# A change to a kernel

A Trainium2 kernel in raw Bass. Each change is traced through the code before it is run; then its result is given, and at the end why.

## The inputs

From the reference program:

~~~python
kernel_name = 'mk_decoder_postln_d2_seqx_r8_03e50f'
~~~

The reference program's inputs, by name, type and shape:

~~~text
x: float32 [128, 64, 128]
ctx_1024: float32 [128, 64, 128]
mask_Bx1xS2_if1: int32 [128, 1, 64]
L0_attn_Wq: float32 [128, 128]
L0_attn_Wk: float32 [128, 128]
L0_attn_Wv: float32 [256, 128]
L0_attn_Wg: float32 [256, 128]
L0_attn_Wgk1: float32 [32, 128]
L0_attn_Wgk2: float32 [128, 32]
L0_attn_bgk2: float32 [128]
L0_attn_Wout: float32 [128, 256]
L0_attn_rms_w: float32 [64]
L0_xattn_Wq: float32 [128, 128]
L0_xattn_bq: float32 [128]
L0_xattn_Wk: float32 [128, 128]
L0_xattn_bk: float32 [128]
L0_xattn_Wo: float32 [128, 128]
L0_xattn_bo: float32 [128]
L0_ffn_w_gate: float32 [512, 128]
L0_ffn_w_up: float32 [512, 128]
L0_ffn_w_down: float32 [128, 512]
L1_attn_W_attn: float32 [128, 384]
L1_attn_b_attn: float32 [384]
L1_attn_W_proj: float32 [128, 128]
L1_attn_b_proj: float32 [128]
L1_attn_temperature: float32 [1]
L1_xattn_Wq: float32 [128, 128]
L1_xattn_Wk: float32 [128, 128]
L1_xattn_Wv: float32 [128, 128]
L1_xattn_Wo: float32 [128, 128]
L1_ffn_base_w: float32 [128, 128]
L1_ffn_base_b: float32 [128]
L1_ffn_lora_A: float32 [128, 8]
L1_ffn_lora_B: float32 [8, 8, 128]
L1_ffn_router_w: float32 [8, 128]
L1_ffn_router_b: float32 [8]
~~~

## The kernel

This version passes the check below. Parts that the changes do not touch are left out, as marked.

~~~python
from contextlib import ExitStack
import numpy as np
import concourse.bass as bass
from concourse import mybir
SUBLAYERS = 6
NSEQ, SEQ, D = 128, 64, 128
P = 128
TILE = 2 * SEQ
NT = NSEQ * SEQ // TILE
G = 4
NG = NT // G
GW = G * TILE
H, HD = 16, 8
OH = H // 2
QH = H // 4
# ... lines 16 to 22 left out
LN_EPS = 1e-5
# ... lines 24 to 33 left out
X = mybir.AxisListType.X
# ... lines 35 to 84 left out
def back(g, p, t, k, groups=NG):
    over, t = (t - k) // G, (t - k) % G
    g, p = g + over, (p + over) % 2
    if not 0 <= g < groups:
        return None
    return g, p, t
class Part:
    def __init__(self, early=None, halves=(), lag=0, parts=2 * G, groups=NG, body=None, drain=None, prepare=None):
        self.early, self.halves, self.lag, self.parts = early, halves, lag, parts
        self.groups, self.body, self.drain, self.prepare = groups, body, drain, prepare or (lambda stage, g: None)
    def ahead(self, t):
        for n in range(t * self.parts // G, (t + 1) * self.parts // G):
            self.early(0, 0, n)
    def slot(self, n):
        for half in self.halves:
            half(n // G, n // G % 2, n % G)
# ... lines 101 to 108 left out
        before = slotted[i - 1] if i else None
        after = slotted[i + 1] if i + 1 < len(slotted) else mix
# ... lines 111 to 127 left out
    before = slotted[-1]
# ... lines 129 to 132 left out
class Counts:
# ... lines 134 to 136 left out
        self.last, self.base, self.adopted = {}, {}, {}
# ... lines 138 to 150 left out
    def await_tile(self, eng, name, g, t):
        self.wait(eng, name, g * G + (t + 1))
    def await_nth(self, eng, name, g, n, per):
        self.wait(eng, name, g * per + n)
# ... lines 155 to 157 left out
    def free_group(self, eng, name, g, per, turn=2):
        if not (isinstance(g, int) and g < turn):
            self.wait(eng, name, (g - turn) * per + per)
    def free_last(self, eng, name, g, t, k):
        if isinstance(g, int) and g * G + t < k:
            return
        self.wait(eng, name, g * G + (t + 1 - k))
# ... lines 165 to 182 left out
    b.dm, b.sm, b.sv, b.dm2, b.v1, b.v2, b.vv, b.shift = (
        sb(n, [P, G], F32) for n in ("dm", "sm", "sv", "dm2", "v1", "v2", "vv", "shift"))
    b.rstd = sb("rstd", [P, 2, G], F32)
    b.nshift = sb("nshift", [P, 2, G], F32)
NORM_SEMS = ("out_done", "h", "stats", "rstd", "norm")
NORM_OPS = 10
def vector_residual(nc, eng, sh, b, c, g, p, t, out_ps):
    c.await_tile(eng, "out_done", g, t)
    c.free_tile(eng, "norm", g, t)
    nc.vector.tensor_tensor(b.h[:, p, t, :], out_ps, tokens(sh, g, t, 1), ALU.add).then_inc(c["h"], 1)
    c.await_tile(eng, "h", g, t)
# ... lines 194 to 196 left out
def pool_moments(nc, eng, sh, b, c, g, p):
    st = b.stats[:, p, :, :]
    half = D // 2
    c.await_tile(eng, "stats", g, G - 1)
    nc.gpsimd.tensor_tensor(b.dm[:, :], st[:, :, 1], st[:, :, 4], ALU.subtract).then_inc(c["rstd"], 1)
    nc.gpsimd.tensor_tensor(b.sm[:, :], st[:, :, 1], st[:, :, 4], ALU.add).then_inc(c["rstd"], 1)
    nc.gpsimd.tensor_tensor(b.sv[:, :], st[:, :, 2], st[:, :, 5], ALU.add).then_inc(c["rstd"], 1)
    c.await_nth(eng, "rstd", g, 3, NORM_OPS)
    nc.gpsimd.tensor_tensor(b.dm2[:, :], b.dm[:, :], b.dm[:, :], ALU.mult).then_inc(c["rstd"], 1)
    nc.gpsimd.tensor_scalar(b.v1[:, :], b.sv[:, :], 1.0 / D, LN_EPS, ALU.mult, ALU.add).then_inc(c["rstd"], 1)
    c.await_nth(eng, "rstd", g, 4, NORM_OPS)
    nc.gpsimd.tensor_scalar(b.v2[:, :], b.dm2[:, :], half / 2.0 / D, 1.0, ALU.mult, ALU.mult).then_inc(c["rstd"], 1)
    c.await_nth(eng, "rstd", g, 6, NORM_OPS)
    nc.gpsimd.tensor_tensor(b.vv[:, :], b.v1[:, :], b.v2[:, :], ALU.add).then_inc(c["rstd"], 1)
    c.await_nth(eng, "rstd", g, 7, NORM_OPS)
    c.free_group(eng, "norm", g, G)
    nc.gpsimd.tensor_tensor(b.rstd[:, p, :], b.vv[:, :], sh.neg_half[:, :], ALU.pow).then_inc(c["rstd"], 1)
    c.await_nth(eng, "rstd", g, 8, NORM_OPS)
    nc.gpsimd.tensor_tensor(b.shift[:, :], b.sm[:, :], b.rstd[:, p, :], ALU.mult).then_inc(c["rstd"], 1)
    c.await_nth(eng, "rstd", g, 9, NORM_OPS)
    nc.gpsimd.tensor_scalar(b.nshift[:, p, :], b.shift[:, :], -0.5, 1.0, ALU.mult, ALU.mult).then_inc(c["rstd"], 1)
def scalar_normalise(nc, eng, sh, b, c, g, p, t):
    c.await_nth(eng, "rstd", g, NORM_OPS, NORM_OPS)
    nc.scalar.activation(tokens(sh, g, t, 1), b.h[:, p, t, :], ACT.Identity,
                         bias=b.nshift[:, p, t:t + 1], scale=b.rstd[:, p, t:t + 1]).then_inc(c["norm"], 1)
def quads(S):
    return S[:, :].rearrange("q (r n) -> q r n", n=512)[:, :, 0:QH * SEQ].rearrange("q r (j k) -> q r j k", k=SEQ)
def tensor_scores(nc, S, still, spread, start=True, stop=True):
# ... lines 225 to 231 left out
def pool_spread(nc, eng, c, spread, flat, heads):
    for j in range(QH):
        nc.gpsimd.tensor_scalar(spread[:, :, :, j, :].rearrange("q t s k -> q (t s) k"),
                                flat.rearrange("q (a k) -> q a k", k=SEQ), heads[:, j:j + 1], 1.0,
                                ALU.mult, ALU.mult).then_inc(c["spread"], 1)
def vector_softmax_in(nc, eng, c, S, mx, pe_in, g, t):
    pp = t % 2
    c.await_tile(eng, "scores", g, t)
    m = mx[:, pp, :].rearrange("q (r j) -> q r j", j=QH)
    nc.vector.tensor_reduce(m, quads(S), X, ALU.max).then_inc(c["mx"], 1)
    c.await_tile(eng, "mx", g, t)
    c.free_last(eng, "exp", g, t, 2)
    nc.vector.tensor_tensor(pe_in[:, pp, :].rearrange("q (r j k) -> q r j k", j=QH, k=SEQ), quads(S),
                            m.unsqueeze(3).to_broadcast([P, 4, QH, SEQ]), ALU.subtract).then_inc(c["sub"], 1)
# ... lines 246 to 248 left out
def attention_over_keys(nc, sh, ac, am, prev):
    with ExitStack() as ctx:
        b = Shared()
        def sb(name, shape, dt=F32):
            return ctx.enter_context(nc.sbuf_tensor(f"keys_{name}", shape, dt))
        def kept(name, shape, dt=F32):
            return sh.ctx.enter_context(nc.sbuf_tensor(f"keys_{name}", shape, dt, side="right"))
        def bank(name, n=1):
# ... lines 257 to 260 left out
        qscale = [kept(f"qscale_{kind}", [P, 1]) for kind in ("causal", "masked")]
# ... lines 262 to 273 left out
        kT, qT = sb("kT", [P, 2, GW]), sb("qT", [P, 2, GW])
        spread = sb("spread", [P, 2, G, 2, QH, SEQ])
        mx = sb("mx", [P, 2, H])
        pe_in = sb("pe_in", [P, 2, H * SEQ])
        pexp = sb("pexp", [P, 2, H * SEQ])
        pT = sb("pT", [P, 2, 8, P])
        rinv = sb("rinv", [P, 2, P])
        oT = sb("oT", [P, 2, P])
        assert nc.sbuf_base <= sh.early_end
        start_at(nc, ctx, "keys", sh.ffn_end)
        vz = sb("vz", [P, 2, G, 2, 4, 96])
        start_at(nc, ctx, "keys_f", max(nc.sbuf_base, sh.second_end))
        bias_left_f, bias_right_f = sb("bias_left_f", [P, TILE]), sb("bias_right_f", [P, H * SEQ])
        S = bank("S", 4)
# ... lines 288 to 304 left out
        c.last = {**{n: ("sub", 2 * NT) for n in range(4)}, 4: ("v", 4 * NG), 5: ("pT", 4 * NT),
                  6: ("h", 2 * NT), 7: ("h", 2 * NT)}
        stage.normed = lambda eng, g: eng.wait_ge(c["norm"], (g + 1) * G)
        @stage.on("sync")
        def _(sp):
            sp.wait_ge(c["prep"], PREP)
# ... lines 311 to 317 left out
                    c.free_tile(sp, "scores", g, G - 1)
# ... lines 319 to 322 left out
        def _(pool):
            def prepare(stage_, g):
                if stage_ == 2 and 4 <= g < 4 + 2 * G:
                    nc.gpsimd.memset(vz[:, (g - 4) // G, (g - 4) % G, :, :, :], 0.0).then_inc(c["zeros"], 1)
            def early(g, p, part):
# ... lines 328 to 333 left out
                    c.free_tile(pool, "scores", g, G - 1)
# ... lines 335 to 340 left out
            def slot(g, p, t):
# ... lines 342 to 345 left out
        def _(pe):
            def prepare(stage_, g):
                if stage_ == 0 and g == 0:
                    pe.wait_ge(c["weights"], NW)
                    pe.wait_ge(c["prep"], 2)
# ... lines 351 to 376 left out
            def early(g, p, part):
                causal = g < NG
                if g == 0 and part == 0:
                    pe.wait_ge(c["prep"], PREP)
# ... lines 381 to 388 left out
                if part == 6:
                    c.await_nth(pe, "qT", g, 1, 1)
# ... lines 391 to 398 left out
                    last.then_inc(c["v_done"], 1)
            def scores(g, p, t):
# ... lines 401 to 403 left out
                if t == 0:
                    c.await_nth(pe, "spread", g, QH, QH)
                    c.await_nth(pe, "qT", g, 1, 1)
# ... lines 407 to 422 left out
                last.then_inc(c["scores"], 1)
# ... lines 424 to 443 left out
            def turn(g, p, t, half):
                if g == 0 and t == 0 and half == 0:
                    prev.c.freed(pe, 5)
                if half == 0:
                    c.await_tile(pe, "exp", g, t)
# ... lines 449 to 456 left out
            def output(g, p, t):
                c.await_tile(pe, "oT", g, t)
# ... lines 459 to 474 left out
        def _(act):
# ... lines 476 to 484 left out
            def early(g, p, part):
                causal = g < NG
                if g == 0 and part == 0:
                    act.wait_ge(c["prep"], PREP)
# ... lines 489 to 493 left out
                if part == 4:
                    c.await_nth(act, "q_done", g, 1, 1)
                    c.free_tile(act, "scores", g, G - 1)
                    nc.scalar.activation(qT[:, p, :], E_[:, :], ACT.Identity, bias=bq[:, 0:1] if causal else 0.0,
                                         scale=qscale[0 if causal else 1][:, 0:1]).then_inc(c["qT"], 1)
                if part == 6:
                    c.await_nth(act, "v_done", g, 1, 1)
# ... lines 501 to 516 left out
            def second(g, p, t):
# ... lines 518 to 521 left out
                if n := back(g, p, t, 0, 2 * NG):
                    gg, _, tt = n
                    if gg == 0 and tt == 0:
                        nc.scalar.preload_act_table_set("exp_and_others")
                    c.await_tile(act, "sub", gg, tt)
                    c.free_last(act, "pT_done", 2 * gg, 2 * tt + 1, 4)
                    nc.scalar.activation(pexp[:, tt % 2, :], pe_in[:, tt % 2, :], ACT.Exp).then_inc(c["exp"], 1)
            return Part(early, (first, second), 7, groups=2 * NG)
        @stage.on("vector")
        def _(dve):
            def prepare(stage_, g):
                if stage_ == 0 and g == -1:
                    dve.wait_ge(c["weights"], NW)
                    nc.vector.memset(ones[:, :], 1.0).then_inc(c["rinv"], 1)
                    nc.vector.tensor_scalar(temp[:, :], temp[:, :], float(np.sqrt(8.0)), None, ALU.mult) \
                        .then_inc(c["rinv"], 1)
                    dve.wait_ge(c["rinv"], 2)
                    nc.vector.tensor_scalar(bv_all[:, :], ones[:, :], bv[:, 0:1], None, ALU.mult).then_inc(c["prep"], 1)
                    nc.vector.reciprocal(qscale[0][:, :], temp[:, :]).then_inc(c["prep"], 1)
                if stage_ == 0 and g == 0:
                    dve.wait_ge(c["bo"], 1)
                    nc.vector.tensor_tensor(bo[:, :], bo[:, :], OB[1][:, 2 * P:2 * P + D], ALU.add).then_inc(c["bo"], 1)
                if stage_ == 0 and g == 6:
                    nc.vector.tensor_copy(bias_left[:, :], bias_left_f[:, :]).then_inc(c["prep"], 1)
                    nc.vector.tensor_copy(bias_right[:, :], bias_right_f[:, :]).then_inc(c["prep"], 1)
                    dve.wait_ge(c["prep"], 2)
                    nc.vector.tensor_scalar(bq[:, :], bq[:, :], qscale[0][:, 0:1], None, ALU.mult).then_inc(c["prep"], 1)
                    nc.vector.memset(qscale[1][:, :], float(1 / np.sqrt(8.0))).then_inc(c["prep"], 1)
                    nc.vector.memset(mask_one[:, :], 1.0).then_inc(c["prep"], 1)
                    nc.vector.tensor_copy(mask_f[:, :], mask_i[:, :]).then_inc(c["prep"], 1)
                    dve.wait_ge(c["prep"], 8)
                    nc.vector.tensor_scalar(mask_b[:, :], mask_f[:, :], 0.0, NEG, ALU.is_equal, ALU.mult) \
                        .then_inc(c["prep"], 1)
            R0 = 2
            def weighted(g, p, t):
                o = OB[t % 2]
                c.await_tile(dve, "pv", g, t)
                c.free_last(dve, "oT", g, t, 2)
                nc.vector.reciprocal(rinv[:, t % 2, :], o[:, P:2 * P]).then_inc(c["rinv"], 1)
                dve.wait_ge(c["rinv"], g * G + (t + 1 + R0))
                c.free_last(dve, "out_done", g, t, 2)
                nc.vector.tensor_tensor(oT[:, t % 2, :], o[:, 0:P], rinv[:, t % 2, :], ALU.mult).then_inc(c["oT"], 1)
            def slot(g, p, t):
                if n := back(g, p, t, 3, 2 * NG):
                    weighted(*n)
                if n := back(g, p, t, 0, 2 * NG):
                    vector_softmax_in(nc, dve, c, S, mx, pe_in, n[0], n[2])
                if n := back(g, p, t, 3, 2 * NG):
                    gg, p2, tt = n
                    if tt == 0 and gg < NG:
                        c.await_nth(dve, "xr", gg, 1, 1)
                    vector_residual(nc, dve, sh, b, c, gg, p2, tt, OB[tt % 2][:, 2 * P:2 * P + D])
            return Part(lambda g, p, part: None, (lambda g, p, t: None, slot), 3, groups=2 * NG, prepare=prepare)
        return stage
# ... lines 576 to 581 stand in the diff
            return sh.ctx.enter_context(nc.sbuf_tensor(f"cross_{name}", shape, dt, side="right"))
        def bank(name, n=1):
            return ctx.enter_context(nc.psum_tensor(f"cross_{name}", [P, n * 512], F32))
        wq, wk, wo = (kept(n, [P, D]) for n in ("wq", "wk", "wo"))
        bq, bk, bo = kept("bq", [P, 1]), kept("bk", [P, 1]), kept("bo", [P, D])
        heads, qscale = kept("heads", [P, QH]), kept("qscale", [P, 1])
        cT = sh.cT
# ... lines 589 to 598 stand in the diff
        start_at(nc, ctx, "cross", sh.second_end)
        b.xT = sb("xT", [P, 2, GW])
        kT, qT = sb("kT", [P, 2, GW]), sb("qT", [P, 2, GW])
        vtok = sb("vtok", [P, 2, G, D])
        spread[0] = sb("spread0", [P, G, 2, QH, SEQ])
        S = bank("S", 4)
        E_ = bank("E")
        OB = bank("O", 2)
# ... lines 607 to 613 stand in the diff
                 (bq[:, :], a["bq"].rearrange("(n a) -> n a", a=1)), (bk[:, :], a["bk"].rearrange("(n a) -> n a", a=1)),
                 (bo[:, :], a["bo"].rearrange("(a n) -> a n", a=1).to_broadcast([P, D]))]
# ... lines 616 to 622 stand in the diff
            for g in range(NG):
                c.free_group(sp, "k_done", g, 1)
                sp.dma_start(cT[:, g % 2, :], a["ctx_T"][:, bass.ds(g * GW, GW)]).then_inc(c[f"ctx{g % 2}"], 16)
        @stage.on("gpsimd")
        def _(pool):
            def early(g, p, part):
                if g == 0 and part == 0:
                    pool.wait_ge(c["weights"], NW)
                if part == 2:
                    c.await_nth(pool, "qT", g, 1, 1)
                    c.free_tile(pool, "scores", g, G - 1)
                    pool_spread(nc, pool, c, spread[p][:, :, :, :, :], qT[:, p, :], heads)
                if part == 6:
                    x = tokens(sh, g).rearrange("q (t d) -> q t d", d=D)
                    c.await_nth(pool, "xT_done", g, 1, 1)
                    nc.gpsimd.tensor_tensor(x, x, bo[:, :].unsqueeze(1).to_broadcast([P, G, D]), ALU.add) \
                        .then_inc(c["xr"], 1)
            def scale_values(g, p, t):
                pp = t % 2
                c.await_tile(pool, "rinv", g, t)
# ... lines 643 to 646 left out
                c.free_last(pool, "pv", g, t, 2)
                nc.gpsimd.tensor_tensor(
                    vz[:, pp, :, :].rearrange("q r (j c) -> q (r j) c", c=40)[:, :, 0:HD],
                    vtok[:, p, t, :].rearrange("q (h c) -> q h c", c=HD),
                    rinv[:, pp, :].unsqueeze(2).to_broadcast([P, H, HD]), ALU.mult).then_inc(c["vz"], 1)
            def halve(g, p, t):
                if g == 0 and t == 0:
                    nc.gpsimd.memset(vz[:, :, :, :], 0.0).then_inc(c["zeros"], 1)
                if n := back(g, p, t, 2):
                    scale_values(*n)
                if n := back(g, p, t, 1):
# ... lines 658 to 666 stand in the diff
            return Part(early, (halve, rest), 3)
        @stage.on("tensor")
        def _(pe):
            def project(w, src, name):
                nc.tensor.matmul(E_[:, :], w[:, :], src, start=True, stop=True).then_inc(c[name], 1)
            def early(g, p, part):
                if g == 0 and part == 0:
                    pe.wait_ge(c["weights"], NW)
                    pe.wait_ge(c["prep"], PREP)
                    prev.c.freed(pe, 4)
                if part == 0:
                    c.free_group(pe, "v", g, 1, turn=1)
# ... lines 679 to 683 left out
                if part == 1:
                    c.await_nth(pe, "xT", g, 1, 1)
                    project(wq, b.xT[:, p, :], "q_done")
                if part == 3:
                    c.await_nth(pe, "qT", g, 1, 1)
                    pe.wait_ge(c[f"ctx{p}"], (g - p) * 8 + 16)
                    project(wk, cT[:, p, :], "k_done")
                if part == 5:
                    c.await_nth(pe, "kT", g, 1, 1)
                    for t in range(G):
                        last = nc.tensor.transpose(E_[:, t * TILE:(t + 1) * TILE], kT[:, p, t * TILE:(t + 1) * TILE],
                                                   sh.ident[:, :])
                    last.then_inc(c["v_done"], 1)
            def scores(g, p, t):
                if g == 0 and t == 0:
                    prev.c.freed(pe, 0, 1, 2, 3)
                if t == 0:
# ... lines 701 to 706 stand in the diff
                if g == 0 and t == 0:
                    prev.c.freed(pe, 5, 6)
                c.await_tile(pe, "vz", g, t)
                c.free_last(pe, "oT", g, t, 1)
                for j in range(QH):
                    for s in range(2):
                        rows = slice(s * SEQ, (s + 1) * SEQ)
                        for r in range(4):
                            last = nc.tensor.matmul(OB[32 * r:32 * r + 32, s * 512:s * 512 + SEQ],
                                                    vz[rows, t % 2, r, 32 * j:32 * j + 32],
                                                    pexp[rows, t, (4 * r + j) * SEQ:(4 * r + j + 1) * SEQ],
                                                    start=j == 0, stop=j == QH - 1)
                last.then_inc(c["pv"], 1)
            def output(g, p, t):
                if g == 0 and t == 0:
                    prev.c.freed(pe, 7)
                c.await_tile(pe, "oT", g, t)
                c.free_last(pe, "h", g, t, 1)
                nc.tensor.matmul(OUT[:, t * D:(t + 1) * D], oT[:, t % 2, :, :].rearrange("q s k -> q (s k)"), wo[:, :],
# ... lines 726 to 736 left out
        def _(act):
            def early(g, p, part):
                if g == 0 and part == 0:
                    act.wait_ge(c["prep"], PREP)
# ... lines 741 to 744 left out
                if part == 1:
                    c.await_nth(act, "q_done", g, 1, 1)
                    c.free_group(act, "spread", g, QH)
                    nc.scalar.activation(qT[:, p, :], E_[:, :], ACT.Identity, bias=bq[:, 0:1], scale=qscale[:, 0:1]) \
                        .then_inc(c["qT"], 1)
                if part == 3:
                    c.await_nth(act, "k_done", g, 1, 1)
                    c.free_tile(act, "scores", g, G - 1)
                    c.free_group(act, "v_done", g, 1)
                    nc.scalar.activation(kT[:, p, :], E_[:, :], ACT.Identity, bias=bk[:, 0:1]).then_inc(c["kT"], 1)
                if part == 5:
                    c.await_nth(act, "v_done", g, 1, 1)
                    c.free_tile(act, "vz", g, G - 1)
                    nc.scalar.activation(vtok[:, p, :, :].rearrange("q t d -> q (t d)"), E_[:, :], ACT.Copy) \
                        .then_inc(c["v"], 1)
            def first(g, p, t):
                if n := back(g, p, t, 3):
                    gg, _, tt = n
                    c.await_tile(act, "pv", gg, tt)
                    c.free_last(act, "out_done", gg, tt, 2)
                    nc.scalar.activation(oT[:, tt % 2, :, :],
                                         OB[:, :].rearrange("q (s n) -> q s n", n=512)[:, :, 0:SEQ], ACT.Copy) \
                        .then_inc(c["oT"], 1)
            def second(g, p, t):
                if n := back(g, p, t, 7):
# ... lines 770 to 799 stand in the diff
                        c.await_nth(dve, "xr", gg, 1, 1)
                    vector_residual(nc, dve, sh, b, c, gg, p2, tt, OUT[:, tt * D:(tt + 1) * D])
                if n := back(g, p, t, 1):
                    invert_sums(*n)
            return Part(lambda g, p, part: None, (lambda g, p, t: None, slot), 3, prepare=prepare)
        return stage
def live(g):
    return 0 <= g < NG
def gated_linear_attention(nc, sh, a):
    with ExitStack() as ctx:
        b = Shared()
        def sb(name, shape, dt=F32):
            return ctx.enter_context(nc.sbuf_tensor(f"gla_{name}", shape, dt))
        def bank(name, n=1):
# ... lines 814 to 820 left out
        bias, ones = sb("bias", [3, G, D], BF16), sb("ones", [3, P], BF16)
# ... lines 822 to 845 left out
        b.stats, b.mv = sb("stats", [P, 2, G, 6]), sb("mv", [P, 2, G, 2])
        b.ve, b.rstd, b.shift, b.nshift = (sb(n, [P, 2, G]) for n in ("ve", "rstd", "shift", "nshift"))
# ... lines 848 to 889 left out
        c.last = {**{n: ("at", 2 * NG * AT) for n in range(GH)}, 4: ("ex", NG * G), 5: ("yT", 2 * NG),
                  6: ("yT", 2 * NG), 7: ("h", 2 * NG)}
        stage.normed = lambda eng, g: eng.wait_ge(c["norm"], (g + 1) * G)
        @stage.on("gpsimd")
        def _(pool):
# ... lines 895 to 931 left out
            def norm_scales(g, p):
                c.await_nth(pool, "moments", g, G, G)
# ... lines 934 to 973 left out
            return Part(body=body, drain=drain)
        @stage.on("tensor")
        def _(pe):
# ... lines 977 to 998 left out
            def queries(g, p):
                c.await_nth(pe, "xT", g, 1, 1)
                free_pair(pe, "yT", g, 0, 1, 2)
                nc.tensor.matmul(EB[:, :], wq[:, :], b.xT[:, p, :], start=True, stop=True).then_inc(c["q_done"], 1)
            def keys(g, p):
                c.await_nth(pe, "qT", g, 1, 1)
# ... lines 1005 to 1139 left out
            return Part(body=body, drain=drain)
        @stage.on("scalar")
        def _(act):
# ... lines 1143 to 1150 left out
            def softplus(g):
# ... lines 1152 to 1155 left out
                nc.scalar.activation(ze[:, :], za[:, :], ACT.Exp, scale=-1.0).then_inc(c["ze"], 1)
                c.await_nth(act, "ze", g, 1, 1)
                nc.scalar.activation(zl[:, :], ze[:, :], ACT.Ln, bias=1.0).then_inc(c["zl"], 1)
            def queries(g, p):
                c.await_nth(act, "q_done", g, 1, 1)
                c.free_group(act, "gram", g, 2)
                nc.scalar.activation(qu[:, p, :, 0:SEQ], EB[:, :].rearrange("q (s k) -> q s k", k=SEQ), ACT.Copy) \
                    .then_inc(c["qT"], 1)
# ... lines 1164 to 1200 left out
            def inverse_roots(g):
# ... lines 1202 to 1204 left out
                nc.scalar.activation(r0[:, :], lns[:, :], ACT.Exp, scale=-0.5).then_inc(c["r_exp"], 1)
# ... lines 1206 to 1210 left out
            def normalise(g, p, t):
                c.await_nth(act, "rstd", g, 4, 4)
                nc.scalar.activation(tokens(sh, g, t, 1), b.h[:, p, t, :], ACT.Identity,
                                     bias=b.nshift[:, p, t:t + 1], scale=b.rstd[:, p, t:t + 1]).then_inc(c["norm"], 1)
# ... lines 1215 to 1275 left out
            return Part(body=body, drain=drain)
        @stage.on("vector")
        def _(dve):
# ... lines 1279 to 1281 left out
            nc.vector.tensor_scalar(wq[:, :], wq[:, :], float(GDK) ** -0.5, None, ALU.mult).then_inc(c["scaled"], 1)
            dve.wait_ge(c["split"], 1)
            nc.vector.tensor_tensor(rest1[:, :], b3[:, :], cut0[:, :], ALU.subtract).then_inc(c["split"], 1)
# ... lines 1285 to 1288 left out
            nc.vector.tensor_tensor(rest2[:, :], rest1[:, :], cut1[:, :], ALU.subtract).then_inc(c["split"], 1)
# ... lines 1290 to 1299 left out
            nc.vector.tensor_copy(bias[:, :, :], b3[:, :].unsqueeze(1).to_broadcast([3, G, D])).then_inc(c["split"], 1)
# ... lines 1301 to 1306 left out
            def upper(g, p, i):
                c.await_nth(dve, "ex", g, 2 * i + 2, G)
                c.await_nth(dve, "qT", g, 1, 1)
# ... lines 1310 to 1343 left out
            def mean_square(g, p):
                c.await_nth(dve, "ss", g, 2, 2)
                c.free_group(dve, "r", g, R, turn=1)
                nc.vector.tensor_scalar(sse[:, :], ss[:, p, :], 1.0 / GDV, LN_EPS, ALU.mult, ALU.add).then_inc(c["r"], 1)
            def refine_roots(g):
# ... lines 1349 to 1353 left out
                nc.vector.tensor_scalar(r3[:, :], r2[:, :], -0.5, 1.5, ALU.mult, ALU.add).then_inc(c["r"], 1)
# ... lines 1355 to 1375 left out
            def moments(g, p):
                c.await_nth(dve, "stats", g, G, G)
                c.free_group(dve, "rstd", g, 4)
                for t in range(G):
                    nc.vector.bn_aggr(b.mv[:, p, t, :], b.stats[:, p, t, :]).then_inc(c["moments"], 1)
# ... lines 1381 to 1419 left out
            return Part(body=body, drain=drain)
        return stage
def quantised_ffn(nc, sh, a, prev):
    with ExitStack() as ctx:
        b = Shared()
        def sb(name, shape, dt=F32):
            return ctx.enter_context(nc.sbuf_tensor(f"ffn_{name}", shape, dt))
        def kept(name, shape, dt=F32):
            return sh.ctx.enter_context(nc.sbuf_tensor(f"ffn_{name}", shape, dt, side="right"))
        def bank(name, dt=F32):
# ... lines 1430 to 1433 left out
        b.mv = sb("mv", [P, 2, G, 2])
        b.ve, b.rstd, b.shift, b.nshift = (sb(n, [P, 2, G]) for n in ("ve", "rstd", "shift", "nshift"))
# ... lines 1436 to 1468 left out
        c.last = {0: ("hh", NT), 1: ("hh", NT), 2: ("hh", NT), 3: ("hh", NT), 4: ("xqT", NG), 5: ("hqT", NT),
                  6: ("h", NT), 7: ("h", NT)}
        stage.normed = lambda eng, g: eng.wait_ge(c["norm"], g + 1)
        @stage.on("gpsimd")
        def _(pool):
            nc.gpsimd.memset(ones[:, :], 1.0).then_inc(c["ones"], 1)
            nc.gpsimd.memset(back_off[:, :], -HALF_OFFSET).then_inc(c["ones"], 1)
            def early(g, p, part):
                if g == 0 and part == 0:
                    pool.wait_ge(c["prep"], 1)
                if part == 0:
# ... lines 1480 to 1491 left out
                    nc.gpsimd.tensor_scalar(xr[:, p, :], xp[:, p, :], 1.0, ROUND_HALF, ALU.mult, ALU.add) \
# ... lines 1493 to 1498 left out
            def quantise_inner(g, p, t):
# ... lines 1500 to 1502 left out
                c.await_tile(pool, "hm", g, t)
                c.free_tile(pool, "inverse", g, t)
                nc.gpsimd.tensor_scalar(h3[:, p, s], hm[:, p, s], fl[:, p, s], 1 / 127.0, ALU.max, ALU.mult) \
                    .then_inc(c["hscale"], 1)
                c.await_tile(pool, "hscale", g, t)
                c.free_tile(pool, "h", g, t)
                nc.gpsimd.tensor_scalar(ho[:, p, s], h3[:, p, s], ud[:, p, s], 1.0, ALU.mult, ALU.mult) \
                    .then_inc(c["ho"], 1)
                c.await_tile(pool, "inverse", g, t)
                c.free_last(pool, "hqT_done", g, t, 2)
# ... lines 1513 to 1530 stand in the diff
                if (n := back(g, p, t, 3)) and n[2] == G - 1:
                    norm_scales(n[0], n[1])
            return Part(early, (slot,), 3, parts=G)
        @stage.on("tensor")
        def _(pe):
            def prepare(stage_, g):
                if stage_ == 0 and g == -1:
# ... lines 1538 to 1542 left out
            def early(g, p, part):
                if g == 0 and part == 0:
                    pe.wait_ge(c["prep"], 1)
                if g == 0 and part == 2:
                    prev.c.freed(pe, 4)
                if part == 2:
                    c.await_nth(pe, "xr", g, 1, 1)
                    c.free_group(pe, "xqT", g, 1, turn=1)
# ... lines 1551 to 1554 left out
            def slot(g, p, t):
                if n := back(g, p, t, 2):
                    gg, _, tt = n
                    if gg == 0 and tt == 0:
                        prev.c.freed(pe, 5, 6, 7)
                    c.await_tile(pe, "hr", gg, tt)
# ... lines 1561 to 1565 left out
                if n := back(g, p, t, 0):
                    gg, pp, tt = n
                    if gg == 0 and tt == 0:
                        prev.c.freed(pe, 0, 1, 2, 3)
                    c.await_nth(pe, "xqT", gg, 1, 1)
                    c.free_last(pe, "hh", gg, tt, 2)
                    x = xqT[:, pp, tt * TILE:(tt + 1) * TILE]
                    nc.tensor.matmul(GB[tt % 2][:, :], x, wi[0][:, :], start=True, stop=True).then_inc(c["gu"], 1)
                    nc.tensor.matmul(UB[tt % 2][:, :], x, wi[1][:, :], start=True, stop=True).then_inc(c["gu"], 1)
                if n := back(g, p, t, 2):
                    gg, _, tt = n
                    c.await_tile(pe, "hqT", gg, tt)
                    c.free_last(pe, "h", gg, tt, 2)
# ... lines 1579 to 1582 left out
            return Part(early, (slot,), 2, parts=G, prepare=prepare)
        @stage.on("scalar")
        def _(act):
            def early(g, p, part):
                if g == 0 and part == 0:
                    act.wait_ge(c["ones"], 2)
                if part == 2:
                    c.await_nth(act, "xqT_done", g, 1, 1)
                    c.free_group(act, "gu", g, 2 * G)
# ... lines 1592 to 1598 stand in the diff
                last.then_inc(c["norm"], 1)
            def slot(g, p, t):
                if n := back(g, p, t, 2):
                    gg, _, tt = n
                    c.await_tile(act, "hqT_done", gg, tt)
                    c.free_last(act, "out_done", gg, tt, 2)
                    nc.scalar.activation(hqT[:, tt % 2, :], HT[:, 0:INNER], ACT.Identity, bias=back_off[:, 0:1]) \
                        .then_inc(c["hqT"], 1)
                if n := back(g, p, t, 0):
                    gg, pp, tt = n
                    if gg == 0 and tt == 0:
                        nc.scalar.preload_act_table_set("silu_and_others")
                    if tt == 0:
                        c.await_nth(act, "gs", gg, 1, 1)
                    c.await_nth(act, "gu", 2 * gg, 2 * tt + 1, G)
                    c.free_last(act, "hh", gg, tt, 2)
                    nc.scalar.activation(sg[:, tt % 2, :], GB[tt % 2][:, :], ACT.Silu,
                                         scale=gs[:, pp, tt:tt + 1]).then_inc(c["sg"], 1)
                if (n := back(g, p, t, 4)) and n[2] == G - 1:
# ... lines 1618 to 1620 left out
        def _(dve):
            def prepare(stage_, g):
# ... lines 1623 to 1631 left out
                if stage_ == 0 and g == 4:
# ... lines 1633 to 1648 left out
                    last.then_inc(c["prep"], 1)
            def early(g, p, part):
# ... lines 1651 to 1663 left out
            def gate_up(g, p, t):
                c.await_tile(dve, "sg", g, t)
# ... lines 1666 to 1669 left out
            def largest(g, p, t):
                c.await_tile(dve, "hh", g, t)
                c.free_tile(dve, "hscale", g, t)
                nc.vector.tensor_reduce(hm[:, p, t:t + 1], hh[:, t % 2, :], X, ALU.max, apply_absolute_value=True) \
                    .then_inc(c["hm"], 1)
            def scale_inner(g, p, t):
                s = slice(t, t + 1)
                c.await_tile(dve, "hscale", g, t)
                c.free_tile(dve, "hr", g, t)
                nc.vector.reciprocal(hs[:, p, s], h3[:, p, s]).then_inc(c["inverse"], 1)
            def residual(g, p, t):
                c.await_tile(dve, "out_done", g, t)
                c.await_tile(dve, "ho", g, t)
                if t == 0:
                    c.free_group(dve, "norm", g, 1)
                nc.vector.scalar_tensor_tensor(b.h[:, p, t, :], OUT[t % 2][:, t * D:(t + 1) * D],
                                               ho[:, p, t:t + 1], tokens(sh, g, t, 1), ALU.mult, ALU.add) \
                    .then_inc(c["h"], 1)
            def stats(g, p, t):
                c.await_tile(dve, "h", g, t)
# ... lines 1690 to 1703 stand in the diff
                if cur:
# ... lines 1705 to 1711 stand in the diff
        b = Shared()
        def sb(name, shape, dt=F32):
            return ctx.enter_context(nc.sbuf_tensor(f"mix_{name}", shape, dt))
        def kept(name, shape, dt=F32):
            return sh.ctx.enter_context(nc.sbuf_tensor(f"mix_{name}", shape, dt, side="right"))
        def bank(name, n=1):
            return ctx.enter_context(nc.psum_tensor(f"mix_{name}", [P, n * 512], F32))
# ... lines 1719 to 1722 left out
        b.stats, b.mv = sb("stats", [P, 2, G, 6]), sb("mv", [P, 2, G, 2])
        b.ve, b.rstd, b.shift, b.nshift = (sb(n, [P, 2, G]) for n in ("ve", "rstd", "shift", "nshift"))
# ... lines 1725 to 1728 left out
        bias, ones = kept("bias", [3, 2, D], BF16), kept("ones", [3, P], BF16)
        small_bias = kept("small_bias", [3, G, W], BF16)
        mx, esum, rm = (sb(n, [P, G]) for n in ("mx", "esum", "rm"))
# ... lines 1732 to 1760 left out
        def _(pool):
            nc.gpsimd.memset(ones[:, :], 1.0).then_inc(c["zeros"], 1)
            nc.gpsimd.memset(small_bias[:, :, :], 0.0).then_inc(c["zeros"], 1)
            def norm_scales(g, p):
                c.await_nth(pool, "moments", g, G, G)
# ... lines 1766 to 1782 left out
        def _(pe):
# ... lines 1784 to 1845 left out
        def _(act):
# ... lines 1847 to 1850 left out
            def exponentials(g):
                c.await_nth(act, "lg", g, 1, 1)
                nc.scalar.activation(ee[:, :, :], lg[:, :, :], ACT.Exp).then_inc(c["ee"], 1)
# ... lines 1854 to 1858 left out
            def normalise(g, p):
                c.await_nth(act, "rstd", g, 4, 4)
                for t in range(G):
                    nc.scalar.activation(tokens(sh, g, t, 1), b.h[:, p, t, :], ACT.Identity,
                                         bias=b.nshift[:, p, t:t + 1], scale=b.rstd[:, p, t:t + 1]).then_inc(c["norm"], 1)
# ... lines 1864 to 1874 left out
        def _(dve):
            def prepare(stage_, g):
                if stage_ == 0 and g == 8:
# ... lines 1878 to 1881 left out
                    nc.vector.tensor_tensor(rest1[:, :], b3[:, :], cut0[:, :], ALU.subtract).then_inc(c["split"], 1)
# ... lines 1883 to 1885 left out
                    nc.vector.tensor_tensor(rest2[:, :], rest1[:, :], cut1[:, :], ALU.subtract).then_inc(c["split"], 1)
# ... lines 1887 to 1897 left out
                    nc.vector.tensor_copy(bias[:, :, :], b3[:, 0:D].unsqueeze(1).to_broadcast([3, 2, D])).then_inc(c["split"], 1)
                    nc.vector.tensor_copy(small_bias[:, :, 0:E], b3[:, D:].unsqueeze(1).to_broadcast([3, G, E])) \
                        .then_inc(c["split"], 1)
            def logits(g):
                c.await_nth(dve, "small", g, 1, 1)
                x = logits_of(g)[:, :, 0:E]
                nc.vector.tensor_reduce(mx[:, :], x, X, ALU.max).then_inc(c["mx"], 1)
                c.await_nth(dve, "mx", g, 1, 1)
                nc.vector.tensor_tensor(lg[:, :, :], x, mx[:, :].unsqueeze(2).to_broadcast([P, G, E]), ALU.subtract) \
                    .then_inc(c["lg"], 1)
            def gates(g, p):
                c.await_nth(dve, "ee", g, 1, 1)
                nc.vector.tensor_reduce(esum[:, :], ee[:, :, :], X, ALU.add).then_inc(c["route"], 1)
# ... lines 1911 to 1917 left out
                nc.vector.tensor_tensor(
                    outer[:, p, :, :].rearrange("q j (e r) -> q j e r", r=R),
                    logits_of(g)[:, :, E:].unsqueeze(2).to_broadcast([P, G, E, R]),
                    gt[:, :, :].unsqueeze(3).to_broadcast([P, G, E, R]), ALU.mult).then_inc(c["outer"], 1)
# ... lines 1922 to 1932 left out
            def moments(g, p):
                c.await_nth(dve, "stats", g, G, G)
                free(dve, "rstd", g, 4, 2)
                for t in range(G):
                    nc.vector.bn_aggr(b.mv[:, p, t, :], b.stats[:, p, t, :]).then_inc(c["moments"], 1)
# ... lines 1938 to 1948 left out
def decoder(nc, d, out):
    sh = Shared()
    sh.dram, sh.counts = d, []
    with ExitStack() as ctx:
# ... lines 1953 to 1968 left out
        w, bias = d["L1_attn_W_attn"], d["L1_attn_b_attn"]
# ... lines 1970 to 1983 left out
        with nc.Block() as block:
            @block.sync
            def _(sp):
# ... lines 1987 to 2006 left out
            def _(pool):
# ... lines 2008 to 2010 left out
            def _(pe):
                sequence([stage.programs["tensor"](pe) for stage in stages])
            @block.scalar
            def _(act):
                sequence([stage.programs["scalar"](act) for stage in stages])
            @block.vector
            def _(dve):
# ... lines 2018 to 2052 left out
~~~

## The check

Each version is built for the chip and then run in the instruction-level simulator with its race detector on. The run must end, and the outputs must be finite and agree with the reference within bounds. A version can fail by a data race, a semaphore race, a deadlock, NaN or inf, wrong values, a read of memory that it has not written, or a refusal by the build. The simulator fills memory that was never written with NaN and refuses most reads of bytes that still belong to an earlier tile.

## Change 1, to the kernel above

~~~diff
--- before.py
+++ after.py
@@ -576,6 +576,7 @@
 def attention_over_queries(nc, sh, a, prev):
     with ExitStack() as ctx:
         b = Shared()
+        LEFT = QH - 1
         def sb(name, shape, dt=F32):
             return ctx.enter_context(nc.sbuf_tensor(f"cross_{name}", shape, dt))
         def kept(name, shape, dt=F32):
@@ -589,10 +590,10 @@
         norm_buffers(sb, b)
         spread = [None, sb("spread1", [P, G, 2, QH, SEQ])]
         vz = sb("vz", [P, 2, 4, 160])
-        mx = sb("mx", [P, 2, H])
-        pe_in = sb("pe_in", [P, 2, H * SEQ])
+        least = sb("least", [P, 2, H])
+        pe_in = sb("pe_in", [P, 2, 4, LEFT, SEQ])
         pexp = sb("pexp", [P, 4, H * SEQ])
-        pairs = sb("pairs", [P, 2, H * SEQ // 2])
+        pairs = sb("pairs", [P, 2, 4, LEFT, SEQ // 2])
         sums, rinv = sb("sums", [P, 2, H]), sb("rinv", [P, 2, H])
         oT = sb("oT", [P, 2, 2, SEQ])
         assert nc.sbuf_base <= sh.early_end
@@ -607,7 +608,7 @@
         OUT = bank("OUT")
         c = Counts(sh, nc, "cross")
         c.new(*NORM_SEMS, "weights", "zeros", "prep", "ctx0", "ctx1", "xr", "xT_done", "xT", "k_done", "kT",
-              "q_done", "qT", "spread", "v_done", "v", "scores", "mx", "sub", "exp", "paired", "sums", "rinv", "vz",
+              "q_done", "qT", "spread", "v_done", "v", "scores", "mx", "sub", "direct", "exp", "paired", "sums", "rinv", "vz",
               "pv", "oT")
         loads = [(wq[:, :], a["wq"]), (wk[:, :], a["wk"]), (wo[:, :], a["wo"]),
                  (heads[:, :], sh.dram["quad_heads"]),
@@ -616,7 +617,7 @@
         NW = 16 * len(loads)
         PREP, ZEROS = 2, 1
         stage = Stage(sh, c, loads)
-        c.last = {**{n: ("sub", NT) for n in range(4)}, 4: ("v", NG), 5: ("oT", NT), 6: ("oT", NT), 7: ("h", NT)}
+        c.last = {**{n: ("exp", NT) for n in range(4)}, 4: ("v", NG), 5: ("oT", NT), 6: ("oT", NT), 7: ("h", NT)}
         stage.normed = lambda eng, g: eng.wait_ge(c["norm"], (g + 1) * G)
         @stage.on("sync")
         def _(sp):
@@ -658,9 +659,9 @@
                     gg, _, tt = n
                     c.await_tile(pool, "exp", gg, tt)
                     c.free_last(pool, "sums", gg, tt, 2)
-                    ev = pexp[:, tt, :].rearrange("q (h f k) -> q h f k", h=H, f=2)
-                    nc.gpsimd.tensor_tensor(pairs[:, tt % 2, :].rearrange("q (h k) -> q h k", h=H),
-                                            ev[:, :, 0, :], ev[:, :, 1, :], ALU.add).then_inc(c["paired"], 1)
+                    ev = pexp[:, tt, :].rearrange("q (r j k) -> q r j k", r=4, j=QH)[:, :, 0:LEFT, :]
+                    nc.gpsimd.tensor_tensor(pairs[:, tt % 2, :, :, :], ev[:, :, :, 0:SEQ // 2], ev[:, :, :, SEQ // 2:],
+                                            ALU.add).then_inc(c["paired"], 1)
             def rest(g, p, t):
                 if (n := back(g, p, t, 3)) and n[2] == G - 1:
                     pool_moments(nc, pool, sh, b, c, n[0], n[1])
@@ -701,6 +702,7 @@
                     c.await_nth(pe, "spread", g, QH, QH)
                     c.await_nth(pe, "kT", g, 1, 1)
                 c.free_last(pe, "sub", g, t, 1)
+                c.free_last(pe, "direct", g, t, 1)
                 tensor_scores(nc, S, kT[:, p, t * TILE:(t + 1) * TILE], spread[p][:, t, :, :, :]) \
                     .then_inc(c["scores"], 1)
             def weigh(g, p, t):
@@ -770,30 +772,51 @@
                     scalar_normalise(nc, act, sh, b, c, *n)
                 if n := back(g, p, t, 0):
                     gg, _, tt = n
-                    c.await_tile(act, "sub", gg, tt)
+                    c.await_tile(act, "mx", gg, tt)
                     c.free_last(act, "pv", gg, tt, 4)
                     c.free_last(act, "paired", gg, tt, 4)
-                    nc.scalar.activation(pexp[:, tt, :], pe_in[:, tt % 2, :], ACT.Exp).then_inc(c["exp"], 1)
+                    c.free_last(act, "rinv", gg, tt, 2)
+                    for r in range(4):
+                        for j in range(LEFT, QH):
+                            h = QH * r + j
+                            last = nc.scalar.activation(pexp[:, tt, h * SEQ:(h + 1) * SEQ], quads(S)[:, r, j, :], ACT.Exp,
+                                                        bias=least[:, tt % 2, h:h + 1], scale=-1.0,
+                                                        accum_out=sums[:, tt % 2, h:h + 1])
+                    last.then_inc(c["direct"], 1)
+                    c.await_tile(act, "sub", gg, tt)
+                    nc.scalar.activation(pexp[:, tt, :].rearrange("q (r j k) -> q r j k", r=4, j=QH)[:, :, 0:LEFT, :],
+                                         pe_in[:, tt % 2, :, :, :], ACT.Exp, scale=-1.0).then_inc(c["exp"], 1)
             return Part(early, (first, second), 7)
         @stage.on("vector")
         def _(dve):
             def prepare(stage_, g):
                 if stage_ == 0 and g == 6:
                     dve.wait_ge(c["weights"], NW)
-                    nc.vector.memset(qscale[:, :], float(1 / np.sqrt(8.0))).then_inc(c["prep"], 1)
+                    nc.vector.memset(qscale[:, :], float(-1 / np.sqrt(8.0))).then_inc(c["prep"], 1)
                     dve.wait_ge(c["prep"], 1)
                     nc.vector.tensor_scalar(bq[:, :], bq[:, :], qscale[:, 0:1], None, ALU.mult).then_inc(c["prep"], 1)
             def invert_sums(g, p, t):
                 pp = t % 2
                 c.await_tile(dve, "paired", g, t)
-                nc.vector.tensor_reduce(sums[:, pp, :], pairs[:, pp, :].rearrange("q (h k) -> q h k", h=H),
-                                        X, ALU.add).then_inc(c["sums"], 1)
+                nc.vector.tensor_reduce(sums[:, pp, :].rearrange("q (r j) -> q r j", j=QH)[:, :, 0:LEFT],
+                                        pairs[:, pp, :, :, :], X, ALU.add).then_inc(c["sums"], 1)
                 c.await_tile(dve, "sums", g, t)
+                c.await_tile(dve, "direct", g, t)
                 c.free_last(dve, "vz", g, t, 2)
                 nc.vector.reciprocal(rinv[:, pp, :], sums[:, pp, :]).then_inc(c["rinv"], 1)
             def slot(g, p, t):
                 if n := back(g, p, t, 0):
-                    vector_softmax_in(nc, dve, c, S, mx, pe_in, n[0], n[2])
+                    gg, _, tt = n
+                    pp = tt % 2
+                    c.await_tile(dve, "scores", gg, tt)
+                    c.free_last(dve, "direct", gg, tt, 2)
+                    m = least[:, pp, :].rearrange("q (r j) -> q r j", j=QH)
+                    nc.vector.tensor_reduce(m, quads(S), X, ALU.min).then_inc(c["mx"], 1)
+                    c.await_tile(dve, "mx", gg, tt)
+                    c.free_last(dve, "exp", gg, tt, 2)
+                    nc.vector.tensor_tensor(pe_in[:, pp, :, :, :], quads(S)[:, :, 0:LEFT, :],
+                                            m[:, :, 0:LEFT].unsqueeze(3).to_broadcast([P, 4, LEFT, SEQ]), ALU.subtract) \
+                        .then_inc(c["sub"], 1)
                 if n := back(g, p, t, 3):
                     gg, p2, tt = n
                     if tt == 0:
@@ -1513,18 +1536,9 @@
                 nc.gpsimd.tensor_scalar(hr[:, t % 2, :], hh[:, t % 2, :], hs[:, p, t:t + 1], ROUND_HALF,
                                         ALU.mult, ALU.add).then_inc(c["hr"], 1)
             def norm_scales(g, p):
-                c.await_nth(pool, "moments", g, G, G)
+                c.await_nth(pool, "rstd", g, 1, 3)
                 c.free_group(pool, "norm", g, 1)
-                nc.gpsimd.tensor_scalar(b.ve[:, p, :], b.mv[:, p, :, 1], 1.0, LN_EPS, ALU.mult, ALU.add) \
-                    .then_inc(c["rstd"], 1)
-                c.await_nth(pool, "rstd", g, 1, 4)
                 nc.gpsimd.tensor_tensor(b.rstd[:, p, :], b.ve[:, p, :], sh.neg_half[:, :], ALU.pow).then_inc(c["rstd"], 1)
-                c.await_nth(pool, "rstd", g, 2, 4)
-                nc.gpsimd.tensor_tensor(b.shift[:, p, :], b.mv[:, p, :, 0], b.rstd[:, p, :], ALU.mult) \
-                    .then_inc(c["rstd"], 1)
-                c.await_nth(pool, "rstd", g, 3, 4)
-                nc.gpsimd.tensor_scalar(b.nshift[:, p, :], b.shift[:, p, :], -1.0, 1.0, ALU.mult, ALU.mult) \
-                    .then_inc(c["rstd"], 1)
             def slot(g, p, t):
                 if n := back(g, p, t, 1):
                     quantise_inner(*n)
@@ -1592,7 +1606,7 @@
                     nc.scalar.activation(xqT[:, p, :], XT[:, 0:GW], ACT.Identity, bias=back_off[:, 0:1]) \
                         .then_inc(c["xqT"], 1)
             def normalise(g, p):
-                c.await_nth(act, "rstd", g, 4, 4)
+                c.await_nth(act, "rstd", g, 3, 3)
                 for t in range(G):
                     last = nc.scalar.activation(tokens(sh, g, t, 1), b.h[:, p, t, :], ACT.Identity,
                                                 bias=b.nshift[:, p, t:t + 1], scale=b.rstd[:, p, t:t + 1])
@@ -1690,14 +1704,22 @@
                 nc.vector.bn_stats(b.stats[:, p, t, :], b.h[:, p, t, :]).then_inc(c["stats"], 1)
             def moments(g, p):
                 c.await_tile(dve, "stats", g, G - 1)
-                c.free_group(dve, "rstd", g, 4)
+                c.free_group(dve, "rstd", g, 3)
                 for t in range(G):
                     nc.vector.bn_aggr(b.mv[:, p, t, :], b.stats[:, p, t, :]).then_inc(c["moments"], 1)
+                c.await_nth(dve, "moments", g, G, G)
+                nc.vector.tensor_scalar(b.ve[:, p, :], b.mv[:, p, :, 1], LN_EPS, None, ALU.add).then_inc(c["rstd"], 1)
+            def shift(g, p):
+                c.await_nth(dve, "rstd", g, 2, 3)
+                nc.vector.scalar_tensor_tensor(b.nshift[:, p, :], b.mv[:, p, :, 0], -1.0, b.rstd[:, p, :],
+                                               ALU.mult, ALU.mult).then_inc(c["rstd"], 1)
             def slot(g, p, t):
                 cur, out = back(g, p, t, 1), back(g, p, t, 3)
                 if cur:
                     gate_up(*cur)
                     largest(*cur)
+                if (n := back(g, p, t, 4)) and n[2] == G - 1:
+                    shift(n[0], n[1])
                 if out:
                     residual(*out)
                     stats(*out)
@@ -1705,7 +1727,7 @@
                     scale_inner(*cur)
                 if out and out[2] == G - 1:
                     moments(out[0], out[1])
-            return Part(early, (slot,), 3, parts=G, prepare=prepare)
+            return Part(early, (slot,), 4, parts=G, prepare=prepare)
         return stage
 def lora_mixture(nc, sh, a, prev):
     with ExitStack() as ctx:
~~~

### Trace

1. Hunks in order.
- 576: adds `LEFT = QH - 1` = 3.
- 589: `mx` becomes `least`; `pe_in` shrinks to [P,2,4,3,64], `pairs` to [P,2,4,3,32].
- 607: new semaphore `direct`.
- 616: `c.last` frees PSUM banks 0-3 (`S`) on `exp` instead of `sub`.
- 658: GpSimd pairs only heads j=0..2 of each quad.
- 701: TensorE `scores` also waits on `direct`.
- 770: ScalarE waits on `mx`, runs four Exp activations that read `quads(S)` from PSUM with `accum_out` into `sums`, increments `direct`, then waits on `sub` and exponentiates `pe_in`. VectorE: `qscale` negated, min in place of max, subtract over three heads, `invert_sums` waits on `direct`.
- 1513, 1592, 1690, 1705: FFN `rstd` count goes from 4 to 3 per group; `ve` and `nshift` move to VectorE; VectorE lag 3 becomes 4.

2. Shapes and first writes. H=16, QH=4, so `range(LEFT, QH)` is j=3 only and h = 3, 7, 11, 15. `least[:, pp, :]` is written whole by the min reduce before `mx` increments, and ScalarE's bias read follows `c.await_tile(act, "mx", gg, tt)`. `pexp[:, tt, :]` gets heads 3, 7, 11, 15 from the direct activations and the other twelve from the final Exp, so all 1024 columns are written. `sums` gets four columns from `accum_out` and twelve from the VectorE reduce. The buffers only shrink, so `assert nc.sbuf_base <= sh.early_end` still holds.

3. Arithmetic. With `qscale` = -1/sqrt(8) and `bq` multiplied by it, `qT` is negated and S = -scores. Then min(S) = -max(scores). The direct path computes exp(-S + min S) = exp(score - max). The other path computes `pe_in` = S - min S and Exp with `scale=-1.0`, the same quantity. The printed `tensor_scores` call adds no mask, so both paths agree with the earlier version. Whether `accum_out` starts from zero on each activation: the Trainium skill does not say.

4. PSUM layout of `S`. `S = bank("S", 4)` is [128, 2048] fp32. `quads(S)` splits it by `n=512` into r = 0..3 and keeps columns 0:256 of each. So bank r holds heads j=0..3 at columns 0-63, 64-127, 128-191, 192-255, on all 128 partitions. ScalarE's `quads(S)[:, r, 3, :]` reads bank r, columns 192-255. VectorE's `quads(S)[:, :, 0:LEFT, :]` reads banks 0-3, columns 0-191. The columns are disjoint, the banks and quadrants are the same.

5. Are those two reads ordered? Tile g=0, t=0.
- VectorE: waits `scores` >= 1, runs the reduce, `mx` becomes 1. It then passes `c.await_tile(dve, "mx", gg, tt)`; `c.free_last(dve, "exp", gg, tt, 2)` returns at once since 0 < 2; `c.free_last(dve, "direct", gg, tt, 2)` was skipped likewise. The subtract issues, reading all four banks.
- ScalarE: `c.await_tile(act, "mx", gg, tt)` needs `mx` >= 1. The `pv`, `paired` and `rinv` waits are skipped for tile 0. The four direct activations issue, reading banks 0, 1, 2, 3.
- `c.await_tile(act, "sub", gg, tt)` stands after `last.then_inc(c["direct"], 1)`, so it does not hold those four back.
Both engines are released by the same increment of `mx`, and neither waits for the other.

6. Middle and last tiles. For g=5, t=2 (tile 22): VectorE waits `direct` >= 21 (tiles 0-20 done) and `exp` >= 21, both about tile 20. ScalarE waits `mx` >= 23, `pv` and `paired` >= 19, `rinv` >= 21. VectorE issues `invert_sums` for tile 21 after the subtract of tile 22 in the same slot, but `rinv` >= 21 is met by tile 20's reciprocal, issued a slot earlier. So no chain links tile 22's subtract to tile 22's direct activations. Tile 63 has the same form: `mx` >= 64, `rinv` >= 62, `direct` >= 62. The gap is present on all 64 tiles.

7. Does read against read count? The Trainium skill, page "PSUM — Partial Sum Buffer", states that any two different engines on one bank and quadrant at once raise `PSUM_COLLISION`, ScalarE read with VectorE read included, whether or not the columns overlap, and that colliding readers mostly get wrong data. It tells authors to guard by bank and quadrant, not address. Before the change only VectorE read `S` in this stage. Now two engines read the same banks unordered: a PSUM bank conflict.

8. TensorE overwrite of `S`. For tile n, `c.free_last(pe, "sub", g, t, 1)` and `c.free_last(pe, "direct", g, t, 1)` need both counts >= n, so both readers of tile n-1 are finished. `direct` rides on the last of four activations only; the same page gives ScalarE's queue as strict FIFO, which fixes issue order and does not by itself state completion order. That is at most a weaker doubt than step 7. The handover on `("exp", NT)` follows `sub` through ScalarE's wait and comes behind the direct activations on the same queue.

9. `sums` and `least` reuse. ScalarE writes `sums[:, tt % 2, h]` after `rinv` of tile n-2, the reciprocal that read that slot. The reciprocal of tile n waits on `sums` and `direct` of tile n. `least` slot pp is rewritten after `direct` of tile n-2. These close on the quoted waits.

10. Deadlock in the cross stage? ScalarE tile n needs `mx` n and `rinv` n-2. VectorE slot n needs `direct` n-2, `exp` n-2 and, in `invert_sums` of n-1, `paired` and `direct` of n-1. TensorE tile n needs `direct` n-1. Every dependence points to an earlier tile or an earlier step of the same tile; the printed waits form no cycle.

11. FFN counts. Group 0: `moments` writes `ve`, `rstd` = 1; GpSimd waits 1, writes `b.rstd`, = 2; `shift` waits 2, = 3; `normalise` waits 3. Group 1 waits 4, 5, 6. `moments(0)` runs at slot 6 (back 3 of tile 3), `shift(0)` at slot 7, `moments(1)` at slot 10, so group 1's first increment is issued on VectorE behind `shift(0)` and the counts keep their meaning. Group 15: `shift` falls at slot 63+4 = 67, which the lag of 4 is there to reach; the lines that run the lag are left out. `nshift[:, p]` is overwritten after GpSimd's `c.free_group(pool, "norm", g, 1)`, reached through the wait on `rstd`. `ve` of group g is rewritten after `c.free_group(dve, "rstd", g, 3)`. The value -mean × rstd is unchanged, and `scalar_tensor_tensor` with SBUF inputs from partition 0 is legal on VectorE.

12. Weighing. The FFN rework and the SBUF reuse close on printed waits. The unordered ScalarE and VectorE reads of banks 0-3 of `S` arise at the first tile of the cross stage and on every later tile, independent of schedule, since no semaphore orders them. The accumulator's starting value is a possible later fault that would show only in values. The forecast is a PSUM bank conflict reported as a data race.

Verdict before the run: it fails with a data race (chance of passing: 25 in 100).

### Result

The version failed with a data race.

~~~text
PsumBankConflict: PSUM bank conflict (core 0): Activation READ(cross_S) and the earlier DVE READ(cross_S) both use PSUM bank 0, partitions 0-31, and nothing orders them: the earlier instruction is DVE instruction #667 and engine Activation is only synchronized with DVE instructions through #666.
Prior Instruction I-27467 : DVE TensorTensor wait:S[cross_mx]>=1 out=[dt.float32@cross_pe_in_set:[[1536, 128], [1, 768]]] in=[dt.float32@cross_S_set:[[2048, 128], [512, 4], [1, 192]], dt.float32@cross_least_set:[[32, 128], [4, 4], [1, 3], [0, 64]]] op=AluOpType.subtract  update:S[cross_sub]++1
Current Instruction I-22589 : ACT Activation wait:S[cross_mx]>=1 out=[dt.float32@cross_pexp_set+192:[[4096, 128], [1, 64]], dt.float32@cross_sums_set+3:[[32, 128], [1, 1]]] in=[dt.float32@cross_S_set+192:[[2048, 128], [1, 64]], dt.float32@cross_least_set+3:[[32, 128], [1, 1]], -1, 0] func=ActivationFunctionType.Exp 
~~~

## Trying a fix

Step 5, with step 7, found this fault. DVE #667 is the subtract; #666 is the minimum reduce whose `cross_mx` increment releases both engines. The direct `Exp` then reads bank 0, partitions 0-31, unordered. Waiting for `sub` before the direct reads supplies the missing edge.

~~~diff
--- before.py
+++ after.py
@@ -773,5 +773,5 @@
                 if n := back(g, p, t, 0):
                     gg, _, tt = n
-                    c.await_tile(act, "mx", gg, tt)
+                    c.await_tile(act, "sub", gg, tt)
                     c.free_last(act, "pv", gg, tt, 4)
                     c.free_last(act, "paired", gg, tt, 4)
@@ -784,5 +784,4 @@
                                                         accum_out=sums[:, tt % 2, h:h + 1])
                     last.then_inc(c["direct"], 1)
-                    c.await_tile(act, "sub", gg, tt)
                     nc.scalar.activation(pexp[:, tt, :].rearrange("q (r j k) -> q r j k", r=4, j=QH)[:, :, 0:LEFT, :],
                                          pe_in[:, tt % 2, :, :, :], ACT.Exp, scale=-1.0).then_inc(c["exp"], 1)
~~~

The subtract follows the reduce through `mx`, so `sub` covers both VectorE reads and the finished `least`. TensorE's `direct` wait orders the next tile's reads behind the four activations. ScalarE waited for `sub` before the change too, so no count changes and no new cycle appears. What remains is anything the first fault hid: the accumulator's starting value, or the FFN's shared `rstd` count and lag of 4. Passing is likely. Chance of passing: 86 in 100.

The patched version passed the check.

The run confirms the cure: ScalarE's direct reads now follow VectorE's subtract on the same banks. The patched version was not run on a chip. It gives up the overlap between the subtract and the four direct activations, which the shared banks rule out while the heads are split by `j`. The direct path, `accum_out` and the FFN rework stay. The FFN hunks passed only together with the rest, so this run does not prove them alone.

## Why change 1 failed

The rule comes from the Trainium skill, page "PSUM — Partial Sum Buffer": two engines must not use one bank and quadrant at once, even as two readers on disjoint columns. In the original kernel the cross stage's ScalarE read `pe_in` in SBUF, never `S`, which protected these lines. A chip could be harmed too, where the two reads overlap in time: that page reports mostly wrong data for colliding readers (not run on a chip).

The trace in hindsight. Steps 4, 5 and 7 decided it. The counts of step 6 hold on a recount: for tile 63, `free_last` with k=2 at g=15, t=3 gives 60+3+1-2 = 62, so `direct` >= 62 and `rinv` >= 62 are right; its counts for tile 22 (21, 23, 19, 21) also hold. Step 11 rested on left-out lines for the lag. The patched version keeps `accum_out`, the single `direct` increment on the last activation and the FFN rework, so the doubts of steps 3, 8 and 11 brought no failure in the simulator; on a chip they are not run.

To carry over. When two of TensorE, ScalarE and VectorE use PSUM, map each engine's accesses to banks and quadrants rather than columns. Either the two share no bank and quadrant, or a semaphore orders the two accesses, reads included.
